# A change to a kernel

A Trainium2 kernel in raw Bass. Each change is traced through the code before it is run; then its result is given, and at the end why.

## The inputs

From the reference program:

~~~python
kernel_name = 'mk_xattn_ffn_d2_seqx_r8_df4a0a'
~~~

The reference program's inputs, by name, type and shape:

~~~text
x: float32 [64, 64, 128]
ctx_768: float32 [64, 64, 96]
mask_BxS_bf1: bool [64, 64]
mask_BxS2_bf1: bool [64, 64]
L0_xattn_Wq: float32 [128, 128]
L0_xattn_Wk: float32 [96, 128]
L0_xattn_Wv: float32 [96, 128]
L0_xattn_W_film_in: float32 [128, 256]
L0_xattn_b_film_in: float32 [256]
L0_xattn_W_film_out: float32 [128, 256]
L0_xattn_b_film_out: float32 [256]
L0_xattn_g_norm_in: float32 [128]
L0_xattn_b_norm_in: float32 [128]
L0_xattn_g_norm_out: float32 [128]
L0_xattn_b_norm_out: float32 [128]
L0_xattn_g_ffn: float32 [128]
L0_xattn_b_ffn: float32 [128]
L0_xattn_W1: float32 [128, 512]
L0_xattn_b1: float32 [512]
L0_xattn_W2: float32 [512, 128]
L0_xattn_b2: float32 [128]
L0_xattn_log_dt: float32 [128]
L0_xattn_A_re: float32 [128, 64]
L0_xattn_A_im: float32 [128, 64]
L0_xattn_C_re: float32 [128, 64]
L0_xattn_C_im: float32 [128, 64]
L0_xattn_D_skip: float32 [128]
L0_xattn_mod_gate: float32 []
L0_ffn_rw1: float32 [128, 512]
L0_ffn_rb1: float32 [512]
L0_ffn_rw2: float32 [512, 8]
L0_ffn_rb2: float32 [8]
L0_ffn_ew1: float32 [8, 128, 512]
L0_ffn_eb1: float32 [8, 512]
L0_ffn_ew2: float32 [8, 512, 128]
L0_ffn_eb2: float32 [8, 128]
L1_xattn_Wq: float32 [128, 128]
L1_xattn_bq: float32 [128]
L1_xattn_Wk: float32 [96, 128]
L1_xattn_bk: float32 [128]
L1_xattn_Wv: float32 [96, 128]
L1_xattn_bv: float32 [128]
L1_xattn_Wo: float32 [128, 128]
L1_xattn_bo: float32 [128]
L1_xattn_scale: float32 [1]
L1_ffn_Wg: float32 [8, 128]
L1_ffn_W1: float32 [8, 256, 128]
L1_ffn_b1: float32 [8, 256]
L1_ffn_A1: float32 [8, 16, 128]
L1_ffn_B1: float32 [8, 256, 16]
L1_ffn_W2: float32 [8, 128, 256]
L1_ffn_b2: float32 [8, 128]
L1_ffn_A2: float32 [8, 16, 256]
L1_ffn_B2: float32 [8, 128, 16]
L1_ffn_W3: float32 [8, 256, 128]
L1_ffn_b3: float32 [8, 256]
L1_ffn_A3: float32 [8, 16, 128]
L1_ffn_B3: float32 [8, 256, 16]
~~~

## The kernel

This version passes the check below. Parts that the changes do not touch are left out, as marked.

~~~python
from contextlib import ExitStack
import numpy as np
import concourse.bass as bass
from concourse import mybir
F32 = mybir.dt.float32
U8 = mybir.dt.uint8
I32 = mybir.dt.int32
U32 = mybir.dt.uint32
F32R = mybir.dt.float32r
ALU = mybir.AluOpType
ACT = mybir.ActivationFunctionType
AX = mybir.AxisListType
P = 128
B, T, D = 64, 64, 128
DC = 96
NT = B * T // P
TB = 4
# ... lines 18 to 22 left out
HID = 512
NE = 8
CAP = 512
HE = 256
# ... lines 27 to 33 stand in the diff
TWO_PI = 2.0 * np.pi
ROUND = float(1.5 * 2 ** 23)
VEC = {}
# ... lines 37 to 42 left out
class Steps:
    def __init__(self, eng, sem):
        self.eng, self.sem, self.n = eng, sem, 0
# ... lines 46 to 57 left out
    def clear(self):
        self.wait()
        self.eng.sem_clear(self.sem)
        self.n = 0
class Marks:
    def __init__(self, eng, sem):
        self.eng, self.sem, self.n = eng, sem, 0
# ... lines 65 to 70 left out
class Chip:
    def __init__(self, nc, ctx):
        self.nc, self.ctx = nc, ctx
        self.own, self.before = [], []
    def sb(self, name, shape, dt=F32, ctx=None):
        return (ctx or self.ctx).enter_context(self.nc.sbuf_tensor(name, shape, dt))
    def ps(self, name, shape, ctx, dt=F32):
        return ctx.enter_context(self.nc.psum_tensor(name, shape, dt))
    def sem(self, name):
        self.own.append(self.nc.alloc_semaphore(name=name))
        return self.own[-1]
# ... lines 82 to 86 left out
        self.own, self.before = [], self.own
class Tile:
    def __init__(self, t, k, j, fixed):
        self.t, self.k, self.j, self.fixed = t, k, j, fixed
# ... lines 91 to 106 left out
def after(eng, sem, n):
    if not isinstance(n, int) or n > 0:
        eng.wait_ge(sem, n)
def wide(ap, shape):
    return ap.to_broadcast(shape)
def block_statistics(dve, step, src, w):
    for k in range(TB):
        step.did(dve.bn_stats(w["st"][:, k, :], src[:, k, :]))
# ... lines 115 to 118 left out
def inverse_root(pool, step, w, done):
    v, r = w["v"][:], w["rstd"][:]
    step.then(pool.tensor_scalar(v, w["mv"][:, :, 1], EPS, None, ALU.add))
    n = v.shape[1]
    pool.tensor_tensor(r, v, w["half"][:, 0:n], ALU.pow).then_inc(done, 1)
def normalise_block(dve, out, src, w):
# ... lines 125 to 130 stand in the diff
        mk8 = C.sb("mk8", [P, NT, T], U8, ctx)
        tm8 = C.sb("tm8", [NT, P], U8, ctx)
        tmf = C.sb("tmf", [NT, P], ctx=ctx)
# ... lines 134 to 143 left out
        st = C.sb("st", [P, NT, 6], ctx=ctx)
        w = {n: C.sb("w_" + n, [P, NT] + k, ctx=ctx) for n, k in (("mv", [2]), ("v", []), ("a", []), ("rstd", []))}
        shift = C.sb("shift", [P, NT], ctx=ctx)
# ... lines 147 to 161 stand in the diff
                xv = A["x"].rearrange("(n b) t d -> (b t) n d", b=2)
                for k in range(4):
                    sp.dma_start(G.X[:, 8 * k:8 * k + 8, :], xv[:, 8 * k:8 * k + 8, :]).then_inc(x_loaded[k], 16)
                for k, name in enumerate(("L0_xattn_W_film_in", "L0_xattn_W_film_out")):
                    sp.dma_start(film0[:, 256 * k:256 * k + 256], A[name]).then_inc(s["film"], 16)
                for k, name in enumerate(("L0_xattn_b_film_in", "L0_xattn_b_film_out")):
# ... lines 168 to 172 left out
                for b2 in range(2):
                    src = bass.AP(m.tensor, b2 * T, [[0, T], [2 * T, NT], [1, T]])
                    sp.dma_start(mk8[T * b2:T * b2 + T, :, :], src).then_inc(s["masks"], 16)
# ... lines 176 to 179 left out
                for dst, src in loads:
                    sp.dma_start(dst, src).then_inc(s["rest"], 16)
                fold.sync(sp)
# ... lines 183 to 187 left out
            def _(pool):
                pool.memset(G.ident[:], 0.0).then_inc(s["zero"], 1)
                pool.memset(G.triu[:], 1.0).then_inc(s["zero"], 1)
                pool.memset(G.ones[:], 1.0).then_inc(s["zero"], 1)
                pool.memset(G.onesrow[:], 1.0).then_inc(s["zero"], 1)
                pool.wait_ge(s["zero"], 4)
                pool.affine_select(out=G.ident[:], in_=G.ident[:], compare_op=ALU.not_equal, fill=1.0,
# ... lines 195 to 200 stand in the diff
                pool.memset(G.half[:], -0.5).then_inc(s["ident"], 1)
                step = Steps(pool, s["step"])
                pool.wait_ge(s["var"], 1)
# ... lines 204 to 207 left out
                var2 = w2["mv"][:, :, 1]
                step.then(pool.tensor_tensor(var2, w["rstd"][:], w["rstd"][:], ALU.mult))
                step.then(pool.tensor_tensor(var2, var2, w["mv"][:, :, 1], ALU.mult))
                inverse_root(pool, step, w2, s["root"])
# ... lines 212 to 223 left out
                pool.wait_ge(s["pool"], 4)
            @block.tensor
            def _(pe):
# ... lines 227 to 243 stand in the diff
            @block.scalar
            def _(act):
                act.dma_start(kin[:, 0, :], A["L0_xattn_A_re"]).then_inc(s["kin"], 16)
# ... lines 247 to 249 left out
                for name, (at, n) in VEC.items():
                    src = A[name]
                    if len(src.shape) == 1:
                        src = src.rearrange("(c p) -> c p", p=D)
                    else:
                        src = src.rearrange("e (c p) -> (e c) p", p=D)
                    act.dma_start(vrow[at:at + n, :], src).then_inc(s["vec"], 16)
                act.preload_act_table(ACT.Exp)
                act.wait_ge(s["vec_ps"], 1)
                act.activation(G.vec[:], psv[:, 0:NVEC], ACT.Copy).then_inc(s["vec_sb"], 1)
                act.wait_ge(s["vec_sb"], 1)
                at = VEC["L0_xattn_log_dt"][0]
                act.activation(G.dt[:], G.vec[:, at:at + 1], ACT.Exp).then_inc(s["exp"], 1)
                act.wait_ge(s["args"], 1)
# ... lines 264 to 285 stand in the diff
            def _(dve):
                step = Steps(dve, s["dve"])
                for k in range(4):
# ... lines 289 to 297 left out
                dve.wait_ge(s["exp"], 1)
# ... lines 299 to 312 left out
                dve.wait_ge(s["exp"], 2)
# ... lines 314 to 358 left out
                dve.wait_ge(s["ident"], 11)
# ... lines 360 to 367 left out
def first_attention(nc, C, A, G):
    scale = 1.0 / float(np.sqrt(DH0).astype(np.float32))
    with ExitStack() as ctx:
# ... lines 371 to 377 left out
        rs, at, abd = two("rs", [P, 2, H0]), two("at", [P, P]), two("abd", [P, P])
# ... lines 379 to 388 left out
        loaded = [C.sem(f"att0_ctx_loaded{j}") for j in range(2)]
        again = [C.sem(f"att0_ctx_again{j}") for j in range(2)]
        ctx_v = A["ctx_768"].rearrange("b t d -> (b t) d")
        with nc.Block() as block:
            @block.sync
            def _(sp):
                def rows(t):
                    return ctx_v[bass.ds(t * P, P), :]
                def slot(x):
                    a, c = x.by(3), x.by(-1)
                    if a.real():
                        after(sp, s["turned"], a.t - 1)
                        sp.dma_start(cs[a.j][:], rows(a.t)).then_inc(loaded[a.j], 16)
# ... lines 402 to 410 left out
            def _(pool):
                step = Steps(pool, s["pool"])
                for j in range(2):
                    for m in (kb[j], abd[j], at[j]):
                        pool.memset(m[:], 0.0).then_inc(s["zero"], 1)
                    pool.memset(us[j][:], 1.0).then_inc(s["zero"], 1)
# ... lines 417 to 443 left out
            def _(pe):
                pe.wait_ge(s["zero"], 8)
                def slot(x):
                    turn, qk, score, attn, vec, film = (x.by(d) for d in (3, 2, 1, -1, -2, -3))
                    if turn.real():
# ... lines 449 to 451 left out
                        pe.wait_ge(loaded[j], (turn.k + 1) * 16)
                        pe.transpose(psa[j][0:DC, P:2 * P], cs[j][:], G.ident[:]).then_inc(s["turned"], 1)
# ... lines 454 to 476 left out
                    if attn.real():
                        pe.wait_ge(s["attn"], attn.t + 1)
                        after(pe, s["u_sb"], attn.t - 1)
                        pe.transpose(psb[attn.j][:, 0:P], at[attn.j][:], G.ident[:]).then_inc(s["attn_turned"], 1)
                march(slot, -3, NT + 3)
            @block.scalar
            def _(act):
                act.preload_act_table(ACT.Exp)
                copy = lambda out, in_: act.activation(out, in_, ACT.Copy)
                def slot(x):
                    turn, qk, attn, vec, film = (x.by(d) for d in (3, 2, -1, -2, -3))
                    if turn.real():
                        j = turn.j
                        act.wait_ge(s["turned"], turn.t + 1)
# ... lines 491 to 496 left out
                    if x.real():
                        act.wait_ge(s["diff"], x.t + 1)
                        act.activation(ee[x.j][:], dd[x.j][:], ACT.Exp, scale=scale).then_inc(s["exp"], 1)
# ... lines 500 to 520 left out
            def _(dve):
                dve.wait_ge(s["zero"], 8)
# ... lines 523 to 542 left out
                def slot(x):
                    t, j, p = x.t, x.j, x.by(-1)
                    if p.real():
                        dve.wait_ge(s["exp"], p.t + 1)
# ... lines 547 to 563 left out
                    if x.real():
                        done = [replace(x, 0, sc[j], h, found) for h in range(2)]
# ... lines 566 to 569 left out
                    if x.real():
                        done += [replace(x, 0, sc[j], h, found) for h in range(2, H0)]
                        for r in range(1, KTOP // 8):
                            found = top(x, r, wk_[j], done)
                            done = [replace(x, r, wk_[j], h, found) for h in range(H0)]
                        last[t] = done[-1]
                march(slot, 0, NT + 1)
def toeplitz(G, sp, row, done):
    src = bass.AP(G.kd.tensor, T - row, [[0, 2], [P, D], [1, T]])
    whole = G.toe[:]
    pitch = whole.ap[0][0]
    dst = bass.AP(whole.tensor, whole.offset + row * pitch, [[T * pitch, 2], [T, D], [1, T]])
    sp.dma_start(dst, src).then_inc(done, 16)
def convolution(nc, C, A, G):
    CH = 16
    NG = D // CH
    with ExitStack() as ctx:
        psy = [C.ps(f"psy{j}", [P, CH, NT], ctx) for j in range(4)]
# ... lines 588 to 590 left out
        with nc.Block() as block:
# ... lines 592 to 599 left out
            def _(pe):
                for g in range(NG):
                    after(pe, s["y_film"], g - 3)
                    for c in range(CH):
                        for b2 in range(2):
                            rows = slice(T * b2, T * b2 + T)
                            mm = pe.matmul(psy[g % 4][rows, c, :], G.toe[rows, g * CH + c, :], G.XM[rows, :, g * CH + c],
# ... lines 607 to 609 left out
            def _(dve):
                for g in range(NG + 1):
                    if g < NG:
                        dve.wait_ge(s["y"], g + 1)
                        after(dve, s["y_shift"], g - 1)
                        dve.tensor_tensor(ym[g % 2][:], psy[g % 4][:].rearrange("p c b -> p b c"),
                                          G.FO[:, :, g * CH:g * CH + CH], ALU.mult).then_inc(s["y_film"], 1)
                    if g > 0:
                        q = g - 1
                        dve.wait_ge(s["y_film"], q + 1)
# ... lines 620 to 704 stand in the diff
        xs = [C.sb(f"comb_xs{j}", [P, TB, D], ctx=ctx) for j in range(2)]
        ln = [{n: C.sb(f"comb_{n}{j}", [P, TB] + k, ctx=ctx) for n, k in (("st", [6]), ("mv", [2]), ("v", []), ("rstd", []))} | {"half": G.half}
              for j in range(2)]
        pst = [C.ps(f"comb_pst{j}", [P, TB * P], ctx) for j in range(2)]
# ... lines 709 to 713 left out
        with nc.Block() as block:
# ... lines 715 to 755 left out
            def _(act):
                for b in range(NBLK):
                    act.wait_ge(s["turned"], b + 1)
                    act.activation(G.XF[:, b * TB * P:(b + 1) * TB * P], pst[b % 2][:], ACT.Copy).then_inc(s["turned_sb"], 1)
def turn_rows(nc, C, G, tag):
    with ExitStack() as ctx:
        xs = [C.sb(f"{tag}xs{j}", [P, TB, D], ctx=ctx) for j in range(2)]
        full = {n: C.sb(tag + n, [P, NT] + k, ctx=ctx) for n, k in (("st", [6]), ("mv", [2]), ("v", []), ("rstd", []))}
        def part(b, n=1):
            return {k: m[:, b * TB:(b + n) * TB] for k, m in full.items()} | {"half": G.half}
        HALF = NBLK // 2
        pst = [C.ps(f"{tag}pst{j}", [P, TB * P], ctx) for j in range(2)]
        s = {n: C.sem(tag + n) for n in ("var", "root", "xs", "turned", "turned_sb", "dve", "pool")}
        with nc.Block() as block:
# ... lines 770 to 776 left out
            def _(dve):
                step = Steps(dve, s["dve"])
                for b in range(NBLK):
                    block_statistics(dve, step, G.X[:, b * TB:(b + 1) * TB, :], part(b)).then_inc(s["var"], 1)
                for b in range(NBLK):
                    dve.wait_ge(s["root"], b // HALF + 1)
                    after(dve, s["turned"], b - 1)
                    normalise_block(dve, xs[b % 2], G.X[:, b * TB:(b + 1) * TB, :], part(b)).then_inc(s["xs"], 1)
            @block.tensor
            def _(pe):
                for b in range(NBLK):
                    pe.wait_ge(s["xs"], b + 1)
                    after(pe, s["turned_sb"], b - 1)
                    for k in range(TB):
                        mm = pe.transpose(pst[b % 2][:, k * P:(k + 1) * P], xs[b % 2][:, k, :], G.ident[:])
                    mm.then_inc(s["turned"], 1)
            @block.scalar
            def _(act):
                act.preload_act_table(ACT.Copy)
                for b in range(NBLK):
                    act.wait_ge(s["turned"], b + 1)
                    act.activation(G.XF[:, b * TB * P:(b + 1) * TB * P], pst[b % 2][:], ACT.Copy).then_inc(s["turned_sb"], 1)
# ... lines 799 to 820 left out
def routing_memory(C, ctx, tag, G):
    idx = C.sb(tag + "idx", [P, NT], ctx=ctx)
    w = {"m": C.sb(tag + "m", [P, 2, NT], ctx=ctx), "e": C.sb(tag + "e", [P, NT, NE], ctx=ctx),
         "idx": [idx[:], idx[:]], "d": C.sb(tag + "d", [P, NT], ctx=ctx),
# ... lines 825 to 831 stand in the diff
    with ExitStack() as ctx:
        def two(name, shape):
            return [C.sb(f"{name}{j}", shape, ctx=ctx) for j in range(2)]
        w1, rw1 = C.sb("w1", [D, HID], ctx=ctx), C.sb("rw1", [D, HID], ctx=ctx)
        w2, rw2 = C.sb("w2", [P, NH, D], ctx=ctx), C.sb("rw2", [P, NH, 32], ctx=ctx)
# ... lines 837 to 845 left out
        sel = C.sb("rt_sel", [P, NT, NE], ctx=ctx)
# ... lines 847 to 849 left out
        spare = C.sb("rt_spare", [P, 2, NT], ctx=ctx)
        empty = C.sb("rt_empty", [P, NE * CAP // P, ROW], ctx=ctx)
# ... lines 852 to 854 left out
        pst = C.ps("mlp_pst", [P, TB * P], ctx)
        psh = [C.ps(f"mlp_psh{c}", [P, TB * P], ctx) for c in range(NH)]
        psy = [C.ps(f"mlp_psy{j}", [P, TB, D], ctx) for j in range(2)]
        psg = C.ps("rt_psg", [P, TB * P], ctx)
# ... lines 859 to 865 stand in the diff
            return 0 <= t < NBLK
        with nc.Block() as block:
            @block.sync
            def _(sp):
                sp.wait_ge(s["padded"], 1)
                for dst, src in ((w1[:], A["L0_xattn_W1"]), (w2[:], A["L0_xattn_W2"].rearrange("(c p) d -> p c d", p=P)),
# ... lines 872 to 876 left out
                    sp.dma_start(dst, src).then_inc(s["weights"], 16)
                sp.wait_ge(s["zeros"], 1)
                sp.wait_ge(s["empty"], 1)
                sp.dma_start(G.slots_in[0:NE * CAP, :].rearrange("(p r) d -> p r d", p=P), empty[:]).then_inc(s["cleared"], 16)
                for k in range(2):
# ... lines 882 to 891 stand in the diff
                step = Steps(pool, s["pool"])
                step.then(pool.tensor_tensor(pick[:], G.ident[:, 0:NE], G.ident[:, 32:32 + NE], ALU.add))
                for c in range(2, NH):
                    step.then(pool.tensor_tensor(pick[:], pick[:], G.ident[:, 32 * c:32 * c + NE], ALU.add))
                pool.sem_inc(s["pick"], 1)
                pool.iota(empty_i[:], pattern=[[1, NE * CAP // P]], base=-NE * CAP, channel_multiplier=NE * CAP // P).then_inc(s["spare"], 1)
                pool.iota(spare_i[:], pattern=[[P * NT, 2], [1, NT]], base=NE * CAP, channel_multiplier=NT).then_inc(s["spare"], 1)
                pool.memset(empty[:], 0.0).then_inc(s["zeros"], 1)
                clear(pool)
# ... lines 901 to 912 left out
            def _(pe):
                pe.wait_ge(s["weights"], 8 * 16)
                for t in range(-1, NBLK + 3):
                    if blk(t + 1):
# ... lines 917 to 920 left out
                        for k in range(TB):
                            mm = pe.transpose(pst[:, k * P:(k + 1) * P], xs[j][:, k, :], G.ident[:])
                        mm.then_inc(s["turned"], 1)
                    if blk(t):
                        pe.wait_ge(s["xf"], t + 1)
                        for c in range(NH):
                            after(pe, r_sb[c], t - 2)
                            pe.matmul(psh[c][:], w1[:, c * P:(c + 1) * P], xf[t % 2][:], start=True, stop=True).then_inc(h_ps[c], 1)
# ... lines 929 to 962 left out
                pe.wait_ge(s["sel"], 1)
                pe.matmul(psl[:, 1, :, :], G.triu[:], sel[:], start=True, stop=False)
                pe.matmul(psl[:, 1, :, :], G.ones[:], run[1][:], start=False, stop=True).then_inc(s["pos"], 1)
            @block.scalar
            def _(act):
                act.preload_act_table(ACT.Gelu)
                for t in range(-1, NBLK + 3):
# ... lines 970 to 977 left out
                    if blk(t - 3):
                        b = t - 3
                        act.wait_ge(s["logits"], b + 1)
                        act.activation(lgt[:, b * TB:(b + 1) * TB, :].rearrange("p k t -> p (k t)"), psg[:], ACT.Copy).then_inc(s["logits_sb"], 1)
                    if blk(t - 2):
                        b = t - 2
                        act.wait_ge(s["turned1"], b + 1)
                        act.activation(xf1[b % 2][:], pst[:], ACT.Identity).then_inc(s["xf1"], 1)
# ... lines 986 to 989 left out
                act.activation(w["d"][:], w["d"][:], ACT.Exp).then_inc(s["exp"], 1)
            @block.vector
            def _(dve):
                step = Steps(dve, s["dve"])
                dve.wait_ge(s["spare"], 2)
                step.did(dve.tensor_copy(spare[:], spare_i[:]))
                step.did(dve.tensor_copy(G.row[:, :, HOME], spare_i[:, 0, :]))
                dve.wait_ge(s["zeros"], 1)
                dve.tensor_copy(empty[:, :, HOME], empty_i[:]).then_inc(s["empty"], 1)
                dve.wait_ge(s["weights"], 8 * 16)
                for t in range(-2, NBLK + 2):
# ... lines 1001 to 1010 left out
                    if blk(close):
# ... lines 1012 to 1014 left out
                        dve.tensor_tensor(xt, xt, psy[close % 2][:], ALU.add).then_inc(s["y_taken"], 1)
# ... lines 1016 to 1036 left out
                src, k = 0, 1
                while k < NT:
                    dve.tensor_copy(run[1 - src][:, 0:k, :], run[src][:, 0:k, :])
                    step.then(dve.tensor_tensor(run[1 - src][:, k:NT, :], run[src][:, k:NT, :], run[src][:, 0:NT - k, :], ALU.add))
                    src, k = 1 - src, 2 * k
                assert src == 1
                dve.sem_inc(s["sel"], 1)
                dve.wait_ge(s["exp"], 1)
                weigh(dve, step, w)
                dve.wait_ge(s["pos"], 1)
# ... lines 1047 to 1049 left out
                step.then(dve.tensor_tensor(sel[:], psl[:, 1, :, :], wide(base[:].unsqueeze(1), [P, NT, NE]), ALU.add))
                slot, keep = w["m"][:, 0, :], w["m"][:, 1, :]
                for k in range(2):
                    oh = w["oh"][k]
                    step.then(dve.tensor_tensor(lg[:], oh[:], sel[:], ALU.mult))
# ... lines 1055 to 1059 left out
                    step.then(dve.tensor_tensor(keep, spare[:, k, :], keep, ALU.mult))
                    step.then(dve.tensor_tensor(keep, spare[:, k, :], keep, ALU.subtract))
                    step.then(dve.tensor_tensor(slot, slot, keep, ALU.add))
                    step.then(dve.tensor_copy(G.slot_in[:, k, :], slot))
def prepare_biases(C, A, tag, name, ctx):
    gs = C.sb(tag + "gs", [P, NBLK, TB, 32], ctx=ctx)
    bd = C.sb(tag + "bd", [P, TB, D], ctx=ctx)
    zero, loaded = C.sem(tag + "zero"), C.sem(tag + "loaded")
    def clear(pool):
        pool.memset(bd[:], 0.0).then_inc(zero, 1)
        pool.memset(gs[:], 0.0).then_inc(zero, 1)
    def load(sp):
        sp.wait_ge(zero, 2)
        for k in range(TB):
# ... lines 1074 to 1088 stand in the diff
                def _(pool):
                    beside(pool)
            @block.tensor
            def _(pe):
                pe.wait_ge(s["gs"], 1)
                for half in range(2):
                    for k in range(NBLK // 2):
                        b = half * (NBLK // 2) + k
                        mm = pe.transpose(pst[half][:, k, :], gs[:, b, :, :].rearrange("p k e -> p (k e)"), G.ident[:])
                    mm.then_inc(s["turned"], 1)
                for b in range(NBLK):
# ... lines 1100 to 1114 stand in the diff
                for b in range(NBLK):
                    dve.wait_ge(s["y"], b + 1)
                    rows = G.X[:, b * TB:(b + 1) * TB, :]
                    dve.tensor_tensor(rows, rows, psy[b % len(psy)][:], ALU.add).then_inc(s["x"], 1)
def send_rows(C, G):
    sent = C.sem("rows_sent")
    def send(pool):
        for t in range(NT):
            for k in range(2):
                pool.indirect_dma_start(G.slots_in, bass.IndirectOffsetOnAxis(ap=G.slot_in[:, k, t:t + 1], axis=0),
                                        G.row[:, t, :], None).then_inc(sent, 16)
        pool.wait_ge(sent, 2 * NT * 16)
    return send
def first_experts(nc, C, A, G):
    eb1 = VEC["L0_ffn_eb1"][0]
    S = CAP // P
    with ExitStack() as ctx:
        w1 = [C.sb(f"ew1{j}", [D, HID], ctx=ctx) for j in range(2)]
        w2 = [C.sb(f"ew2{j}", [P, 4, D], ctx=ctx) for j in range(2)]
# ... lines 1134 to 1141 left out
        psh = [C.ps(f"ex_psh{c}", [P, CAP], ctx) for c in range(4)]
        pst = C.ps("ex_pst", [P, CAP], ctx)
        psy = [C.ps(f"ex_psy{j}", [P, S, D], ctx) for j in range(2)]
# ... lines 1145 to 1147 left out
        loaded = [C.sem(f"ex_weights{j}") for j in range(2)]
# ... lines 1149 to 1151 left out
        with nc.Block() as block:
            @block.sync
            def _(sp):
                for e in range(NE):
# ... lines 1156 to 1160 left out
                    sp.dma_start(w1[j][:], A["L0_ffn_ew1"][e]).then_inc(loaded[j], 16)
                    sp.dma_start(w2[j][:], A["L0_ffn_ew2"][e].rearrange("(c p) d -> p c d", p=P)).then_inc(loaded[j], 16)
# ... lines 1163 to 1174 left out
            def _(pe):
                def turn(e):
                    pe.wait_ge(rows[e % 2], (e // 2 + 1) * 16)
                    after(pe, s["turned_sb"], e)
                    for k in range(S):
                        mm = pe.transpose(pst[:, k * P:(k + 1) * P], xr[e % 2][:, k, 0:D], G.ident[:])
                    mm.then_inc(s["turned"], 1)
                turn(0)
                for e in range(NE):
                    j = e % 2
                    pe.wait_ge(loaded[j], (e // 2 + 1) * 32)
                    pe.wait_ge(s["turned_sb"], e + 1)
                    for c in range(4):
                        after(pe, h_sb[c], e)
                        pe.matmul(psh[c][:], w1[j][:, c * P:(c + 1) * P], xt[j][:], start=True, stop=True).then_inc(h_ps[c], 1)
# ... lines 1190 to 1208 left out
            def _(dve):
# ... lines 1210 to 1230 left out
                for e in range(NE):
                    dve.wait_ge(s["turned"], e + 1)
                    dve.tensor_copy(xt[e % 2][:], pst[:]).then_inc(s["turned_sb"], 1)
# ... lines 1234 to 1237 left out
def second_attention(nc, C, A, G):
# ... lines 1239 to 1241 left out
    with ExitStack() as ctx:
# ... lines 1243 to 1255 left out
        sm, ri, rc, rt, of = two("sm", [P, H1]), two("ri", [P, H1]), two("rc", [P, H1, DH1]), two("rt", [P, P]), two("of", [P, P])
# ... lines 1257 to 1267 left out
        with nc.Block() as block:
            @block.sync
            def _(sp):
                for dst, name in ((wq, "Wq"), (wk, "Wk"), (wv, "Wv"), (wo, "Wo")):
                    sp.dma_start(dst[:], A["L1_xattn_" + name]).then_inc(s["weights"], 16)
# ... lines 1273 to 1275 left out
            def _(pool):
# ... lines 1277 to 1284 left out
                pool.sem_inc(s["zero"], 1)
                for j in range(2):
                    step.then(pool.memset(vb[j][:], 0.0))
                pool.sem_inc(s["zero"], 1)
# ... lines 1289 to 1378 left out
            def _(act):
# ... lines 1380 to 1382 left out
                ident = ACT.Identity
                def exp(g, half):
# ... lines 1385 to 1446 left out
                        dve.tensor_reduce(sm[x.j][:], pp[x.j][:], AX.X, ALU.add).then_inc(s["sums"], 1)
# ... lines 1448 to 1451 left out
                        dve.tensor_tensor(of[c.j][:], pso[:, 0:P], rt[c.j][:], ALU.mult).then_inc(s["of"], 1)
# ... lines 1453 to 1462 left out
def second_router(nc, C, A, G, clear, load):
    with ExitStack() as ctx:
# ... lines 1465 to 1471 left out
        with nc.Block() as block:
# ... lines 1473 to 1480 left out
            def _(pe):
                pe.wait_ge(s["wg"], 16)
                pe.transpose(psw[:], wg[:], G.ident[0:NE, 0:NE]).then_inc(s["wg_ps"], 1)
# ... lines 1484 to 1488 left out
            def _(act):
                act.preload_act_table(ACT.Exp)
                act.wait_ge(s["wg_ps"], 1)
                act.activation(wgt[:], psw[:], ACT.Copy).then_inc(s["wg_sb"], 1)
                act.wait_ge(s["d"], 1)
                act.activation(w["d"][:], w["d"][:], ACT.Exp).then_inc(s["exp"], 1)
            @block.vector
            def _(dve):
# ... lines 1497 to 1501 left out
                dve.wait_ge(s["exp"], 1)
                weigh(dve, step, w)
def second_experts(nc, C, A, G):
    b1i, b3i = VEC["L1_ffn_b1"][0], VEC["L1_ffn_b3"][0]
    NC = HE // P
    with ExitStack() as ctx:
        def two(name, shape, dt=F32):
# ... lines 1509 to 1514 left out
        psy = [C.ps(f"e1_psy{j}", [P, TB, D], ctx) for j in range(2)]
        s = {n: C.sem("e1_" + n) for n in ("w_high", "w_low", "x_high", "x_low", "y", "y_sum", "stored")}
        h_ps = [[C.sem(f"e1_h{m}_ps{c}") for c in range(NC)] for m in (1, 3)]
        silu = [C.sem(f"e1_silu{c}") for c in range(NC)]
        hh_sb = [C.sem(f"e1_hh{c}") for c in range(NC)]
        with nc.Block() as block:
# ... lines 1521 to 1540 left out
            def _(pe):
                def product(e, n, j):
                    after(pe, s["y_sum"], n - 1)
                    for c in range(NC):
                        pe.wait_ge(hh_sb[c], n + 1)
                        for k in range(TB):
                            mm = pe.matmul(psy[j][:, k, :], hh[j][:, c, k * P:(k + 1) * P], G.w2[:, e, c, :],
                                           start=(c == 0 and k == 0), stop=(c == NC - 1), skip_group_check=True)
                    mm.then_inc(s["y"], 1)
# ... lines 1550 to 1578 left out
            def _(pool):
# ... lines 1580 to 1583 left out
                for e in range(NE):
                    pool.wait_ge(s["w_high"], e + 1)
                    pool.tensor_tensor(wl[e % 2][:], G.w13[:, e, :, :, :], wh[e % 2][:].bitcast(F32), ALU.subtract).then_inc(s["w_low"], 1)
            @block.vector
            def _(dve):
                def cut(e):
                    dve.tensor_copy(wh[e % 2][:], G.w13[:, e, :, :, :]).then_inc(s["w_high"], 1)
# ... lines 1591 to 1618 left out
def program(nc, A, out, last=99):
    with ExitStack() as ctx:
        C, G = Chip(nc, ctx), Globals()
        G.kd = nc.dram_tensor("s4d_kernel", (D, P), F32, kind="Internal").ap()
        G.slots_in = nc.dram_tensor("slots_in", (NE * CAP + 2 * B * T, ROW), F32, kind="Internal").ap()
        G.planes = nc.dram_tensor("planes", (NE * CAP + 2 * B * T, D), F32, kind="Internal").ap()
        G.out = out
        G.X = C.sb("X", [P, NT, D])
        G.row = C.sb("XT", [P, NT, ROW])
        G.XT = G.row[:, :, 0:D]
        G.ctxT = C.sb("ctxT", [DC, B * T])
        G.ident = C.sb("ident", [P, P])
        G.triu = C.sb("triu", [P, P])
        G.ones = C.sb("ones", [P, P])
        G.onesrow = C.sb("onesrow", [1, P])
        G.iota8 = C.sb("iota8", [P, NE])
        G.vec = C.sb("vec", [P, NVEC])
        G.tmask = C.sb("tmask", [P, NT])
        G.mg = C.sb("mg", [P, 1])
        G.dt = C.sb("dt", [P, 1])
        G.rstd2 = C.sb("rstd2", [P, NT])
        G.half = C.sb("minus_half", [P, NT])
        G.w13 = C.sb("w13_folded", [D, NE, 2, HE // P, P])
        G.w2 = C.sb("w2_folded", [P, NE, HE // P, D])
# ... lines 1643 to 1661 left out
        with ExitStack() as late:
            G.XF = C.sb("XF", [D, B * T], ctx=late)
            G.gate = C.sb("gate", [P, NT, NE], ctx=late)
            G.slot_in = C.sb("slot_in", [P, 2, NT], dt=U32, ctx=late)
# ... lines 1666 to 1675 stand in the diff
                C.end_phase()
            if last >= 7:
                combine_rows(nc, C, G)
# ... lines 1679 to 1681 left out
            if last >= 8:
                turn_rows(nc, C, G, "turn3_")
                C.end_phase()
                with ExitStack() as ctx2:
                    memory, clear, load = prepare_biases(C, A, "gb1_", "L1_ffn_b2", ctx2)
                    second_router(nc, C, A, G, clear, load)
                    C.end_phase()
                    add_gated_biases(nc, C, G, "gb1_", memory)
# ... lines 1690 to 1694 left out
def kernel(**inputs):
# ... lines 1696 to 1699 left out
    for name, a in inputs.items():
        a = np.ascontiguousarray(a)
        arrays[f"in_{name}"] = a
        args[name] = nc.dram_tensor(f"in_{name}", a.shape, mybir.dt.from_np(a.dtype), kind="ExternalInput").ap()
# ... lines 1704 to 1707 left out
~~~

## The check

Each version is built for the chip and then run in the instruction-level simulator with its race detector on. The run must end, and the outputs must be finite and agree with the reference within bounds. A version can fail by a data race, a semaphore race, a deadlock, NaN or inf, wrong values, a read of memory that it has not written, or a refusal by the build. The simulator fills memory that was never written with NaN and refuses most reads of bytes that still belong to an earlier tile.

## Change 1, to the kernel above

~~~diff
--- before.py
+++ after.py
@@ -27,7 +27,6 @@
 R = 16
 ROW = D + 4
 HOME, FIRST, PROB = D, D + 1, D + 2
-EARLY = 5
 EPS = 1e-5
 MASKED = -1e30
 TAKEN = -3e38
@@ -125,6 +124,90 @@
     for k in range(TB):
         m = dve.tensor_scalar(out[:, k, :], src[:, k, :], w["mv"][:, k, 0:1], w["rstd"][:, k:k + 1], ALU.subtract, ALU.mult)
     return m
+class Fold:
+    NC = HE // P
+    DEPTH = 3
+    def __init__(self, C, A, G, ctx):
+        self.A, self.G = A, G
+        NC = self.NC
+        def sb(name, shape, n):
+            return [C.sb(f"fold_{name}{j}", shape, ctx=ctx) for j in range(n)]
+        self.wr, self.w2r = sb("wr", [P, 2, NC, D], self.DEPTH), sb("w2r", [D, HE], self.DEPTH)
+        self.br, self.b2r = (C.sb("fold_" + n, [P, NE, k], ctx=ctx) for n, k in (("br", P), ("b2r", 32)))
+        self.ar, self.a2 = C.sb("fold_ar", [P, NE, D], ctx=ctx), C.sb("fold_a2", [P, NE // 4, HE], ctx=ctx)
+        self.bt, self.bt2 = sb("bt", [P, P], 2), C.sb("fold_bt2", [P, NE // 4, P], ctx=ctx)
+        self.pst = C.ps("fold_pst", [P, 4, P], ctx)
+        self.ps1 = C.ps("fold_ps1", [P, 2 * NC, 512], ctx)
+        self.ps2 = C.ps("fold_ps2", [P, NC, D], ctx)
+        self.s = {n: C.sem("fold_" + n) for n in ("zero", "factors", "bt2", "bt2_sb", "bt", "bt_sb", "w1", "w1_sb", "w2", "w2_sb")}
+        self.loaded = [C.sem(f"fold_loaded{j}") for j in range(self.DEPTH)]
+        self.factors = 0
+    def clear(self, pool):
+        pool.memset(self.br[:], 0.0).then_inc(self.s["zero"], 1)
+        pool.memset(self.b2r[:], 0.0).then_inc(self.s["zero"], 1)
+    def sync(self, sp):
+        A, NC = self.A, self.NC
+        def part(dst, src):
+            sp.dma_start(dst, src).then_inc(self.s["factors"], 16)
+            self.factors += 16
+        self.load(sp, 0)
+        sp.wait_ge(self.s["zero"], 2)
+        for m, n in enumerate("13"):
+            for c in range(NC):
+                g = 32 * (m * NC + c)
+                part(self.br[:, :, g:g + R], A["L1_ffn_B" + n][:, c * P:c * P + P, :].rearrange("e p r -> p e r"))
+                part(self.ar[g:g + R, :, :], A["L1_ffn_A" + n].rearrange("e r d -> r e d"))
+        part(self.b2r[:, :, 0:R], A["L1_ffn_B2"].rearrange("e d r -> d e r"))
+        for i in range(4):
+            part(self.a2[32 * i:32 * i + R, :, :], A["L1_ffn_A2"].rearrange("(q i) r h -> i r q h", i=4)[i])
+        for e in range(1, NE):
+            after(sp, self.s["w2"], e + 1 - self.DEPTH)
+            self.load(sp, e)
+    def load(self, sp, e):
+        j, A = e % self.DEPTH, self.A
+        for m, W in enumerate(("W1", "W3")):
+            sp.dma_start(self.wr[j][:, m, :, :], A["L1_ffn_" + W][e].rearrange("(c p) d -> p c d", p=P)).then_inc(self.loaded[j], 16)
+        sp.dma_start(self.w2r[j][:], A["L1_ffn_W2"][e]).then_inc(self.loaded[j], 16)
+    def turn_second(self, pe):
+        pe.wait_ge(self.s["factors"], 13 * 16)
+        for q in range(NE // 4):
+            mm = pe.transpose(self.pst[:, q, :], self.b2r[:, 4 * q:4 * q + 4, :].rearrange("d e r -> d (e r)"), self.G.ident[:])
+        mm.then_inc(self.s["bt2"], 1)
+    def turn(self, pe, e):
+        after(pe, self.s["bt2_sb"], 1)
+        after(pe, self.s["bt_sb"], e)
+        pe.transpose(self.pst[:, 2, :], self.br[:, e, :], self.G.ident[:]).then_inc(self.s["bt"], 1)
+    def product(self, pe, e):
+        b, j, NC, ident = e % self.DEPTH, e % 2, self.NC, self.G.ident
+        pe.wait_ge(self.loaded[b], (e // self.DEPTH + 1) * 3 * 16)
+        after(pe, self.s["w1_sb"], e)
+        pe.wait_ge(self.s["bt_sb"], e + 1)
+        for k in range(2 * NC):
+            pe.matmul(self.ps1[:, k, 0:P], self.wr[b][:, k // NC, k % NC, :], ident[:], start=True, stop=False)
+        for k in range(2 * NC):
+            g = 32 * k
+            mm = pe.matmul(self.ps1[:, k, 0:P], self.ar[g:g + R, e, :], self.bt[j][g:g + R, :], start=False, stop=True)
+        mm.then_inc(self.s["w1"], 1)
+        after(pe, self.s["w2_sb"], e)
+        g, q = 32 * (e % 4), e // 4
+        for c in range(NC):
+            o = self.ps2[:, c, :]
+            pe.matmul(o, self.w2r[b][:, c * P:(c + 1) * P], ident[:], start=True, stop=False)
+            mm = pe.matmul(o, self.a2[g:g + R, q, c * P:(c + 1) * P], self.bt2[g:g + R, q, :], start=False, stop=True)
+        mm.then_inc(self.s["w2"], 1)
+    def keep_second(self, act):
+        act.wait_ge(self.s["bt2"], 1)
+        act.activation(self.bt2[:], self.pst[:, 0:NE // 4, :], ACT.Copy).then_inc(self.s["bt2_sb"], 1)
+    def keep_turned(self, act, e):
+        act.wait_ge(self.s["bt"], e + 1)
+        after(act, self.s["w1"], e - 1)
+        act.activation(self.bt[e % 2][:], self.pst[:, 2, :], ACT.Copy).then_inc(self.s["bt_sb"], 1)
+    def keep_weights(self, act, e):
+        G = self.G
+        act.wait_ge(self.s["w1"], e + 1)
+        act.activation(G.w13[:, e, :, :, :].rearrange("d m c p -> d (m c) p"), self.ps1[:, :, 0:P], ACT.Copy).then_inc(self.s["w1_sb"], 1)
+        act.wait_ge(self.s["w2"], e + 1)
+        act.activation(G.w2[:, e, :, :], self.ps2[:], ACT.Copy).then_inc(self.s["w2_sb"], 1)
 def setup(nc, C, A, G):
     with ExitStack() as ctx:
         vrow = C.sb("vrow", [NVEC, D], ctx=ctx)
@@ -147,15 +230,14 @@
         w2 = {"mv": C.sb("w_mv2", [P, NT, 2], ctx=ctx), "v": C.sb("w_v2", [P, NT], ctx=ctx), "a": w["a"], "rstd": G.rstd2, "half": G.half}
         w["half"] = G.half
         psv = C.ps("psv", [P, 512], ctx)
-        pst = C.ps("pst", [P, 512], ctx)
+        pst = psv[:, 256:512]
         psw = C.ps("psw", [P, 512], ctx)
         s = {n: C.sem("setup_" + n) for n in (
             "kin", "vec", "masks", "film", "rest", "zero", "ident", "vec_ps", "vec_sb",
             "exp", "args", "trig", "var", "root", "shift", "kpad", "kd", "dve", "act", "pool", "step", "tmf", "tm_ps",
             "wv", "wvt_ps", "wvt", "film_mg", "fold_ps", "fold")}
         x_loaded = [C.sem(f"setup_x{k}") for k in range(4)]
-        fold = Fold(C, A, G, "fold0_", list(range(EARLY)), 2, ctx)
-        fold.start(C, ctx, [C.sem(f"fold0_loaded{j}") for j in range(2)])
+        fold = Fold(C, A, G, ctx)
         with nc.Block() as block:
             @block.sync
             def _(sp):
@@ -195,6 +277,7 @@
                                    base=0, pattern=[[-1, P]], channel_multiplier=1).then_inc(s["ident"], 1)
                 pool.affine_select(out=G.triu[:], in_=G.triu[:], compare_op=ALU.is_gt, fill=0.0,
                                    base=0, pattern=[[1, P]], channel_multiplier=-1).then_inc(s["ident"], 1)
+                fold.clear(pool)
                 for e in range(NE):
                     pool.memset(G.iota8[:, e:e + 1], float(e - NE)).then_inc(s["ident"], 1)
                 pool.memset(kpad[:, 0:T], 0.0).then_inc(s["ident"], 1)
@@ -227,17 +310,18 @@
                 pe.wait_ge(s["ident"], 1)
                 pe.wait_ge(s["vec"], 16 * len(VEC))
                 pe.transpose(psv[:, 0:NVEC], vrow[:], G.ident[0:NVEC, 0:NVEC]).then_inc(s["vec_ps"], 1)
-                for i in range(EARLY + 1):
-                    if i < EARLY:
-                        fold.turn(pe, i)
-                    if i > 0:
-                        fold.product(pe, i - 1)
-                    if i == 2:
+                fold.turn_second(pe)
+                for e in range(NE + 1):
+                    if e < NE:
+                        fold.turn(pe, e)
+                    if e > 0:
+                        fold.product(pe, e - 1)
+                    if e == 3:
                         pe.wait_ge(s["tmf"], 1)
                         pe.transpose(pst[:, 0:NT], tmf[:], G.ident[0:NT, 0:NT]).then_inc(s["tm_ps"], 1)
                         pe.wait_ge(s["wv"], 16)
                         pe.transpose(psw[:, 0:DC], G.wv[:], G.ident[0:DC, 0:DC]).then_inc(s["wvt_ps"], 1)
-                    if i == 3:
+                    if e == 4:
                         pe.wait_ge(s["wvt"], 1)
                         pe.wait_ge(s["film_mg"], 1)
                         pe.matmul(psw[0:DC, :], wvt[:], fmg[:], start=True, stop=True).then_inc(s["fold_ps"], 1)
@@ -264,22 +348,23 @@
                 act.activation(kt[:, 3, :], kt[:, 0, :], ACT.Exp).then_inc(s["exp"], 1)
                 act.wait_ge(s["args"], 2)
                 act.activation(kt[:, 4:6, :], kt[:, 4:6, :], ACT.Sin).then_inc(s["trig"], 1)
-                for i in range(EARLY + 1):
-                    if i < EARLY:
-                        fold.keep_turned(act, i)
-                    if i > 0:
-                        fold.keep_weights(act, i - 1)
-                    if i == 2:
+                fold.keep_second(act)
+                for e in range(NE + 1):
+                    if e < NE:
+                        fold.keep_turned(act, e)
+                    if e > 0:
+                        fold.keep_weights(act, e - 1)
+                    if e == 3:
                         act.wait_ge(s["tm_ps"], 1)
                         act.activation(G.tmask[:], pst[:, 0:NT], ACT.Copy, scale=1.0 / H0).then_inc(s["vec_sb"], 1)
                         act.wait_ge(s["wvt_ps"], 1)
                         act.activation(wvt[:], psw[:, 0:DC], ACT.Copy).then_inc(s["wvt"], 1)
-                    if i == 3:
+                    if e == 4:
                         act.wait_ge(s["fold_ps"], 1)
                         act.activation(G.filmw[0:DC, :], psw[0:DC, :], ACT.Copy).then_inc(s["fold"], 1)
-                    if i == 0:
+                    if e == 0:
                         act.wait_ge(s["shift"], 1)
-                    for t in range(8 * i, min(8 * i + 8, NT)):
+                    for t in range(4 * e, min(4 * e + 4, NT)):
                         act.activation(G.XT[:, t, :], G.X[:, t, :], ACT.Identity, scale=w["rstd"][:, t:t + 1],
                                        bias=shift[:, t:t + 1])
             @block.vector
@@ -620,85 +705,6 @@
                         after(dve, s["y_sum"], q - 1)
                         dve.tensor_tensor(yn[q % 2][:], ym[q % 2][:], G.FO[:, :, D + q * CH:D + q * CH + CH],
                                           ALU.add).then_inc(s["y_shift"], 1)
-class Fold:
-    NC = HE // P
-    LOADS = 9
-    def __init__(self, C, A, G, tag, which, depth, ctx):
-        self.A, self.G, self.which, self.depth, self.tag = A, G, which, depth, tag
-        NC = self.NC
-        self.wr, self.w2r, self.br, self.b2r, self.ar, self.a2 = (
-            [C.sb(f"{tag}{name}{j}", shape, ctx=ctx) for j in range(depth)]
-            for name, shape in (("wr", [P, 2, NC, D]), ("w2r", [D, HE]), ("br", [P, 2, NC, R]), ("b2r", [D, R]),
-                                ("ar", [R, 2, D]), ("a2", [R, HE])))
-    def load(self, sp, i, done):
-        e, j, A = self.which[i], i % self.depth, self.A
-        for m, (W, Bn, An) in enumerate((("W1", "B1", "A1"), ("W3", "B3", "A3"))):
-            sp.dma_start(self.wr[j][:, m, :, :], A["L1_ffn_" + W][e].rearrange("(c p) d -> p c d", p=P)).then_inc(done, 16)
-            sp.dma_start(self.br[j][:, m, :, :], A["L1_ffn_" + Bn][e].rearrange("(c p) r -> p c r", p=P)).then_inc(done, 16)
-            sp.dma_start(self.ar[j][:, m, :], A["L1_ffn_" + An][e]).then_inc(done, 16)
-        sp.dma_start(self.w2r[j][:], A["L1_ffn_W2"][e]).then_inc(done, 16)
-        sp.dma_start(self.b2r[j][:], A["L1_ffn_B2"][e]).then_inc(done, 16)
-        sp.dma_start(self.a2[j][:], A["L1_ffn_A2"][e]).then_inc(done, 16)
-    def start(self, C, ctx, loaded=None):
-        tag = self.tag
-        self.bt = [C.sb(f"{tag}bt{j}", [R, 2 * self.NC + 1, P], ctx=ctx) for j in range(2)]
-        self.ps1 = [C.ps(f"{tag}ps1{j}", [P, 512], ctx) for j in range(2)]
-        self.ps2 = [C.ps(f"{tag}ps2{j}", [P, 512], ctx) for j in range(2)]
-        self.s = {n: C.sem(tag + n) for n in ("bt", "bt_sb", "w", "w_sb")}
-        self.loaded = loaded
-    def sync(self, sp):
-        for i in range(len(self.which)):
-            after(sp, self.s["w"], i + 1 - self.depth)
-            self.load(sp, i, self.loaded[i % self.depth])
-    def tensor(self, pe):
-        n = len(self.which)
-        for i in range(n + 1):
-            if i < n:
-                self.turn(pe, i)
-            if i > 0:
-                self.product(pe, i - 1)
-    def turn(self, pe, i):
-        b, j, NC = i % self.depth, i % 2, self.NC
-        if self.loaded:
-            pe.wait_ge(self.loaded[b], (i // self.depth + 1) * self.LOADS * 16)
-        after(pe, self.s["w_sb"], i - 1)
-        for m in range(2):
-            for c in range(NC):
-                k = m * NC + c
-                pe.transpose(self.ps1[j][0:R, k * P:(k + 1) * P], self.br[b][:, m, c, :], self.G.ident[:])
-        pe.transpose(self.ps2[j][0:R, 0:P], self.b2r[b][:], self.G.ident[:]).then_inc(self.s["bt"], 1)
-    def product(self, pe, i):
-        b, j, NC, ident = i % self.depth, i % 2, self.NC, self.G.ident
-        pe.wait_ge(self.s["bt_sb"], i + 1)
-        for m in range(2):
-            for c in range(NC):
-                k = m * NC + c
-                o = self.ps1[j][:, k * P:(k + 1) * P]
-                pe.matmul(o, self.wr[b][:, m, c, :], ident[:], start=True, stop=False)
-                pe.matmul(o, self.ar[b][:, m, :], self.bt[j][:, k, :], start=False, stop=True)
-        for c in range(NC):
-            o = self.ps2[j][:, c * D:(c + 1) * D]
-            pe.matmul(o, self.w2r[b][:, c * P:(c + 1) * P], ident[:], start=True, stop=False)
-            mm = pe.matmul(o, self.a2[b][:, c * P:(c + 1) * P], self.bt[j][:, 2 * NC, :], start=False, stop=True)
-        mm.then_inc(self.s["w"], 1)
-    def scalar(self, act):
-        n = len(self.which)
-        for i in range(n + 1):
-            if i < n:
-                self.keep_turned(act, i)
-            if i > 0:
-                self.keep_weights(act, i - 1)
-    def keep_turned(self, act, i):
-        j, NC = i % 2, self.NC
-        act.wait_ge(self.s["bt"], i + 1)
-        after(act, self.s["w"], i - 1)
-        act.activation(self.bt[j][:, 0:2 * NC, :], self.ps1[j][0:R, :].rearrange("r (k p) -> r k p", p=P), ACT.Copy)
-        act.activation(self.bt[j][:, 2 * NC, :], self.ps2[j][0:R, 0:P], ACT.Copy).then_inc(self.s["bt_sb"], 1)
-    def keep_weights(self, act, i):
-        e, j, NC, G = self.which[i], i % 2, self.NC, self.G
-        act.wait_ge(self.s["w"], i + 1)
-        act.activation(G.w13[:, e, :, :, :].rearrange("d m c p -> d (m c p)"), self.ps1[j][:], ACT.Copy)
-        act.activation(G.w2[:, e, :, :].rearrange("p c d -> p (c d)"), self.ps2[j][:, 0:NC * D], ACT.Copy).then_inc(self.s["w_sb"], 1)
 def combine_rows(nc, C, G):
     with ExitStack() as ctx:
         ya = C.sb("comb_y", [P, 2, NT, D], ctx=ctx)
@@ -825,7 +831,7 @@
          "oh": [C.sb(tag + f"oh{k}", [P, NT, NE], ctx=ctx) for k in range(2)],
          "p": C.sb(tag + "p", [P, 2, NT], ctx=ctx), "gate": G.gate[:]}
     return w
-def first_mlp_and_router(nc, C, A, G, clear, load, fold):
+def first_mlp_and_router(nc, C, A, G, clear, load):
     gv, bv = VEC["L0_xattn_g_ffn"][0], VEC["L0_xattn_b_ffn"][0]
     b1, rb1 = VEC["L0_xattn_b1"][0], VEC["L0_ffn_rb1"][0]
     NH = HID // P
@@ -859,7 +865,7 @@
         psl = psh[0][:].rearrange("p (a n e) -> p a n e", a=2, n=NT)
         s = {n: C.sem("mlp_" + n) for n in (
             "weights", "xs", "turned", "xf", "y", "y_taken", "biased", "xn", "turned1", "xf1", "logits", "logits_sb", "summed", "pick", "padded",
-            "d", "exp", "sel", "pos", "dve", "pool", "spare", "zeros", "empty", "cleared", "fold")}
+            "d", "exp", "sel", "pos", "dve", "pool", "spare", "zeros", "empty", "cleared")}
         var, root = ([C.sem(f"mlp_{n}{q}") for q in range(3)] for n in ("var", "root"))
         h_ps, h_sb, r_ps, r_sb = ([C.sem(f"mlp_{n}{c}") for c in range(NH)] for n in ("h_ps", "h_sb", "r_ps", "r_sb"))
         def blk(t):
@@ -882,10 +888,7 @@
                     plane = G.planes[NE * CAP + k * B * T:NE * CAP + (k + 1) * B * T, :].rearrange("(p r) d -> p r d", p=P)
                     sp.dma_start(plane, empty[:, :, 0:D]).then_inc(s["cleared"], 16)
                 load(sp)
-                for i in range(len(fold.which)):
-                    fold.load(sp, i, s["fold"])
                 sp.wait_ge(s["cleared"], 3 * 16)
-                sp.wait_ge(s["fold"], len(fold.which) * fold.LOADS * 16)
             @block.gpsimd
             def _(pool):
                 pool.memset(rw2[:], 0.0).then_inc(s["padded"], 1)
@@ -1074,15 +1077,13 @@
             sp.dma_start(bd[32 * k:32 * k + NE, k, :], A[name]).then_inc(loaded, 16)
         sp.wait_ge(loaded, TB * 16)
     return (gs, bd), clear, load
-def add_gated_biases(nc, C, G, tag, memory, beside=None, fold=None):
+def add_gated_biases(nc, C, G, tag, memory, beside=None):
     with ExitStack() as ctx:
         gs, bd = memory
         gt = C.sb(tag + "gt", [P, NBLK, P], ctx=ctx)
         pst = [C.ps(f"{tag}pst{j}", [P, NBLK // 2, P], ctx) for j in range(2)]
-        psy = [C.ps(f"{tag}psy{j}", [P, TB, D], ctx) for j in range(2 if fold else 6)]
+        psy = [C.ps(f"{tag}psy{j}", [P, TB, D], ctx) for j in range(6)]
         s = {n: C.sem(tag + n) for n in ("gs", "turned", "turned_sb", "y", "x")}
-        if fold:
-            fold.start(C, ctx)
         with nc.Block() as block:
             if beside:
                 @block.gpsimd
@@ -1100,15 +1101,11 @@
                     pe.wait_ge(s["turned_sb"], b // (NBLK // 2) + 1)
                     after(pe, s["x"], b - len(psy) + 1)
                     pe.matmul(psy[b % len(psy)][:], gt[:, b, :], bd[:], start=True, stop=True).then_inc(s["y"], 1)
-                if fold:
-                    fold.tensor(pe)
             @block.scalar
             def _(act):
                 for half in range(2):
                     act.wait_ge(s["turned"], half + 1)
                     act.activation(gt[:, half * NBLK // 2:(half + 1) * NBLK // 2, :], pst[half][:], ACT.Copy).then_inc(s["turned_sb"], 1)
-                if fold:
-                    fold.scalar(act)
             @block.vector
             def _(dve):
                 dve.tensor_copy(gs[:, :, :, 0:NE], G.gate[:].rearrange("p (b k) e -> p b k e", k=TB)).then_inc(s["gs"], 1)
@@ -1666,10 +1663,9 @@
             if last >= 3:
                 with ExitStack() as ctx2:
                     memory, clear, load = prepare_biases(C, A, "gb0_", "L0_ffn_eb2", ctx2)
-                    fold = Fold(C, A, G, "fold1_", list(range(EARLY, NE)), NE - EARLY, ctx2)
-                    first_mlp_and_router(nc, C, A, G, clear, load, fold)
+                    first_mlp_and_router(nc, C, A, G, clear, load)
                     C.end_phase()
-                    add_gated_biases(nc, C, G, "gb0_", memory, send_rows(C, G), fold)
+                    add_gated_biases(nc, C, G, "gb0_", memory, send_rows(C, G))
                     C.end_phase()
             if last >= 6:
                 first_experts(nc, C, A, G)
~~~

### Trace

1. Hunks in order.
   - `EARLY` is removed.
   - A new `Fold` class has depth 3, stacked factors `br`, `b2r`, `ar`, `a2`, PSUM `fold_pst`, `fold_ps1`, `fold_ps2`, and 10 + 3 semaphores.
   - In setup, `pst = psv[:, 256:512]` and `Fold` is built once.
   - Pool gains `fold.clear(pool)`.
   - The PE and ACT loops run over `NE + 1`, with the extras moved to `e == 3` and `e == 4`. XT is written 4 tiles per trip.
   - The old `Fold` is deleted. The MLP phase loses its `fold` argument, loads, semaphore and wait.
   - `add_gated_biases` always has 6 `psy`. The calls in `program` are adjusted.

2. PSUM room. Setup has psv (1 bank), psw (1), fold_pst [P,4,128] fp32 = 2 KiB (1), ps1 [P,4,512] (4 banks), and ps2 [P,2,128] = 1 KiB (1 at most). That makes 8 of 8 among the printed allocations. All earlier sizes are whole banks, so each `ps1[:, k, 0:P]` starts its own bank. In `add_gated_biases`, 2 `pst` of 2 KiB plus 6 `psy` of 2 KiB is 8 banks, and the `gb1_` call already had that shape.

3. SBUF room. New fold bytes per partition: wr 6144, w2r 3072, br 4096, b2r 1024, ar 4096, a2 2048, bt 1024, bt2 1024, in all 22528. The old total was 16000 (4096 + 2048 + 512 + 128 + 2048 + 2048 + 5120). Growth is about 6.4 KiB in setup, and the later phase shrinks. The full total cannot be formed because the allocations in lines 1643 to 1661 are left out.

4. Factor loads. Are shapes and counts right? `part` runs 2 × 2 × 2 = 8 times in the m,c loop, once for b2r and 4 times for a2. That is 13, which matches `pe.wait_ge(self.s["factors"], 13 * 16)`. `br[:, :, g:g+R]` is [128,8,16] and the source `e p r -> p e r` is [128,8,16]. `ar[g:g+R]` is [16,8,128]. `a2[32*i:32*i+R]` is [16,2,256], and the source indexed by i is [R,2,HE]. All agree.

5. Unwritten bytes. `br` and `b2r` have gaps of 16 columns in every 32, and the transposes read all of them. `fold.clear` fills both with zero, and `sp.wait_ge(self.s["zero"], 2)` orders the DMAs after both memsets. PE then follows through `factors`. `ar` and `a2` have unwritten rows 16 to 31 of each quadrant, but the matmuls take only `[g:g + R]`. Every byte read has a writer before it.

6. Algebra. The transpose of `br[:, e, :]` puts B^T of k = m*NC+c on rows 32k to 32k+15. The k product adds `ar[g:g+R,e,:].T @ bt[g:g+R]` = A^T B^T onto `wr.T`, the same as the old code. For w2, `b2r[:, 4q:4q+4, :]` turned puts expert e on row 32*(e%4), plane e//4. `product` uses `g, q = 32 * (e % 4), e // 4`, and a2 has the same i = e%4, q = e//4. For e = 5, g = 32 and q = 1 on both sides. The output layout `d (m c) p` is filled from `ps1[:, :, 0:P]`, 4 × 128 on each side.

7. Accumulation flags. Four groups are open at once: four `start=True`, then four `start=False`. Could one start clear another's bits? By the Trainium skill's PSUM page a start clears only the bank it writes, and k selects a bank, so no. In ps2 both c share a bank. c = 0 is finished by its second matmul before c = 1 starts, and clearing bits leaves the data, so c = 0 keeps its sum.

8. Row tiles. The K = 16 operands start at 0, 32, 64 and 96, which the skill's TensorE page allows for lhsT and rhs alike. Different row tiles of one tiling mode must not write one bank and quadrant at once. The four short matmuls go to four banks. In ps2 a short tile meets only full-height matmuls, which share its row group, as in the old code with tile 0. This gives no bank conflict between disjoint row tiles.

9. `fold_pst` handshakes. `turn_second` writes planes 0 and 1. ACT waits `bt2` 1, copies and increments `bt2_sb`. `turn(0)` waits `bt2_sb` 1, which also covers PE's later reads of bt2. `turn(e)` waits `bt_sb` e, so plane 2 is rewritten only after its copy. `keep_turned(2)` waits `w1` 1 before overwriting `bt[0]`, whose only readers are the w1 matmuls of product(0).

10. ps1, ps2 and weight slots. `product(1)` waits `w1_sb` 1 and, before ps2, `w2_sb` 1. ACT increments these after its copies. `load(3)` waits `w2` 1, after product(0) has read slot 0, and product(3) waits `loaded[0]` 96. `load(7)` waits `w2` 5, and product(7) uses slot 1 at 3*48 = 144, the third load there (1, 4, 7). Each slot semaphore gets its next increments only after the previous wait was met, so partial counts cannot mix.

11. Deadlock, first trips. SP issues load(0), then waits for Pool's zeros. Pool reaches these after its `zero` 4 wait, with no dependence on fold. PE does the vec transpose before the factor wait, so ACT's `vec_ps` is served. PE trip 0: turn(0). ACT: keep_second, keep_turned(0), `shift`, then XT tiles 0 to 3. PE trip 1: turn(1), product(0). ACT trip 1: keep_turned(1), keep_weights(0).

12. Deadlock, middle and end. At trip 3 PE does turn(3), product(2), then the tmf and wv transposes. ACT does keep_turned(3), keep_weights(2), then waits `tm_ps` and `wvt_ps`. At trip 4 PE's turn(4) needs `bt_sb` 4, already given, and `wvt` comes from ACT's trip 3. Trip 8: product(7), keep_weights(7), and `range(32, 32)` is empty. XT covers 8 × 4 = 32 tiles.
    SP now needs `w2` 5, and product(4) lies behind the `film_mg` wait. Could `film_mg` need an SP line after `fold.sync`? Lines 183 to 187 and the producer of `film_mg` are left out. The printed film loads precede `fold.sync`, and no printed line shows a cycle.

13. Shared psv bank. PE writes `pst[:, 0:NT]` at trip 3 in the bank that held the vec transpose. ACT reads `psv[:, 0:NVEC]`, waits `vec_sb`, and only later increments `bt_sb`. PE has already waited `bt_sb` 3 in product(2), so write and read are ordered. NVEC is at most 128 because it is the partition count of `vrow`, so the columns do not overlap either.

14. Removed waits. The MLP phase loses only the fold DMAs and their own wait, and `cleared` stays. In `add_gated_biases`, b = 6 waits `x` 1 before reusing psy[0]. Experts 5 to 7 of `G.w13` and `G.w2` are now written in setup, into tensors held by the outer context. No printed use of `EARLY`, `LOADS`, `which` or `start` remains.

15. Weighing. No fault follows from the printed lines. The riskiest new access is the four open groups with row-tiled accumulation in ps1. It is closed by the `[P, 2 * NC, 512]` shape, one bank per k. Remaining doubt lies in unseen SBUF totals, operands starting at partition 96, and the hidden `film_mg` producer. The version is expected to pass.

Verdict before the run: it passes the check (chance of passing: 82 in 100).

### Result

The version passed the check. It also gave the right result on a Trainium2 chip.

## Why change 1 passed

A near version failed with a data race:

~~~text
PsumBankConflict: PSUM bank conflict (core 0): PE WRITE(fold_ps10) and the earlier PE WRITE(fold_ps10) both use PSUM bank 4, partitions 0-31, and nothing orders them: the earlier instruction is PE instruction #7 and engine PE is only synchronized with PE instructions through #4. PSUM collision: two Tensor Engine matmuls from different row tiles (stationary operands at SBUF partitions 0 and 32, tiling mode 32x128) write the same PSUM bank quadrant (partitions 0-127 and 0-127) without ordering. The PE array runs different row tiles of one tiling mode concurrently; on trn2 this is NRT error 1004 (PSUM_COLLISION) at 4 or more fp32 columns per matmul and silently wrong sums at 1-2 columns.
[cut]
~~~

From that version to this one (the hunks that bear on the fault; 3 others are left out):

~~~diff
--- before.py
+++ after.py
@@ -138,7 +138,7 @@
         self.bt, self.bt2 = sb("bt", [P, P], 2), C.sb("fold_bt2", [P, NE // 4, P], ctx=ctx)
         self.pst = C.ps("fold_pst", [P, 4, P], ctx)
-        self.ps1 = [C.ps(f"fold_ps1{j}", [P, 2 * NC, P], ctx) for j in range(2)]
-        self.ps2 = [C.ps(f"fold_ps2{j}", [P, NC, D], ctx) for j in range(2)]
-        self.s = {n: C.sem("fold_" + n) for n in ("zero", "factors", "bt2", "bt2_sb", "bt", "bt_sb", "w", "w_sb")}
+        self.ps1 = C.ps("fold_ps1", [P, 2 * NC, 512], ctx)
+        self.ps2 = C.ps("fold_ps2", [P, NC, D], ctx)
+        self.s = {n: C.sem("fold_" + n) for n in ("zero", "factors", "bt2", "bt2_sb", "bt", "bt_sb", "w1", "w1_sb", "w2", "w2_sb")}
         self.loaded = [C.sem(f"fold_loaded{j}") for j in range(self.DEPTH)]
         self.factors = 0
@@ -181,18 +181,19 @@
         b, j, NC, ident = e % self.DEPTH, e % 2, self.NC, self.G.ident
         pe.wait_ge(self.loaded[b], (e // self.DEPTH + 1) * 3 * 16)
-        after(pe, self.s["w_sb"], e - 1)
+        after(pe, self.s["w1_sb"], e)
         pe.wait_ge(self.s["bt_sb"], e + 1)
-        for m in range(2):
-            for c in range(NC):
-                k, g = m * NC + c, 32 * (m * NC + c)
-                o = self.ps1[j][:, k, :]
-                pe.matmul(o, self.wr[b][:, m, c, :], ident[:], start=True, stop=False)
-                pe.matmul(o, self.ar[g:g + R, e, :], self.bt[j][g:g + R, :], start=False, stop=True)
+        for k in range(2 * NC):
+            pe.matmul(self.ps1[:, k, 0:P], self.wr[b][:, k // NC, k % NC, :], ident[:], start=True, stop=False)
+        for k in range(2 * NC):
+            g = 32 * k
+            mm = pe.matmul(self.ps1[:, k, 0:P], self.ar[g:g + R, e, :], self.bt[j][g:g + R, :], start=False, stop=True)
+        mm.then_inc(self.s["w1"], 1)
+        after(pe, self.s["w2_sb"], e)
+        g, q = 32 * (e % 4), e // 4
         for c in range(NC):
-            g, q = 32 * (e % 4), e // 4
-            o = self.ps2[j][:, c, :]
+            o = self.ps2[:, c, :]
             pe.matmul(o, self.w2r[b][:, c * P:(c + 1) * P], ident[:], start=True, stop=False)
             mm = pe.matmul(o, self.a2[g:g + R, q, c * P:(c + 1) * P], self.bt2[g:g + R, q, :], start=False, stop=True)
-        mm.then_inc(self.s["w"], 1)
+        mm.then_inc(self.s["w2"], 1)
     def keep_second(self, act):
         act.wait_ge(self.s["bt2"], 1)
~~~

The easiest place to break is `product`. Four short matmuls per expert take their stationary rows from `self.ar[g:g + R, e, :]` at partitions 0, 32, 64 and 96, so they are four row tiles, all writing partitions 0 to 127.

The rule, from the message and the PSUM skill page: matmuls of different row tiles of one tiling mode may not write one bank and quadrant at once, and queue order on PE does not separate them.

In the near version `ps1[j]` is `[P, 2 * NC, P]`, 2048 bytes per partition, so all four k share one bank. The message reports PE writes to `fold_ps10` in bank 4 from stationary partitions 0 and 32, tiling mode 32x128, with nothing ordering them; these are likely the k = 0 and k = 1 short matmuls.

The passing version declares `self.ps1 = C.ps("fold_ps1", [P, 2 * NC, 512], ctx)` and writes `self.ps1[:, k, 0:P]`: 2048 bytes per k, one bank each. `ps2` is now a single tensor in one bank, but both of an expert's short matmuls there use the same `g = 32 * (e % 4)`, and `after(pe, self.s["w2_sb"], e)` makes PE wait for ACT's copy of the previous expert, which itself waits on `w2`, before the next g writes it. Single-buffered `ps1` is guarded by `after(pe, self.s["w1_sb"], e)`.

The trace in hindsight. Steps 7 and 8 decided it: one bank per k, and one row group per expert in `ps2`. Step 10 gives the wait that separates consecutive experts' row tiles in `ps2`. Step 8 is wrong that a short tile in `ps2` meets "only full-height matmuls": the other c's short matmul shares its row tile, and successive experts bring other row tiles to that bank, which the wait in step 10 keeps apart.

Step 10 is right that each slot semaphore gets its next increments "only after the previous wait was met": `load(3)` waits for `w2` 1, which does follow product(0)'s wait, but the three DMAs of one load share a semaphore; that is harmless because the full 48 of each load is awaited.

Step 12 rested on left-out lines for the producer of `film_mg`, and step 3 could not total SBUF. The result settles both: no hang and no lack of space.

To carry over. When small-K matmuls are moved to operands at different 32-partition starts, check that matmuls from different row tiles of one tiling mode write different PSUM banks or quadrants, or that a wait (here on a reader's semaphore) or an explicit drain stands between them.
